# A change to a kernel

A Trainium2 kernel in raw Bass. Each change is traced through the code before it is run; then its result is given, and at the end why.

## The inputs

From the reference program:

~~~python
kernel_name = 'mk_xattn_ffn_d1_seqx_r8_cd3f0d'
~~~

The reference program's inputs, by name, type and shape:

~~~text
x: float32 [4, 256, 256]
itok_BxS_13_99985: int32 [4, 256]
ctx_2048: float32 [4, 256, 256]
L0_ffn_router_weight: float32 [16, 256]
L0_ffn_e_bias: float32 [16]
L0_ffn_w_up: float32 [16, 256, 128]
L0_ffn_w_down: float32 [16, 128, 256]
L0_ffn_shared_up: float32 [256, 512]
L0_ffn_shared_down: float32 [512, 256]
~~~

## The kernel

This version passes the check below.

~~~python
import concourse.bass as bass
from concourse import mybir
from contextlib import ExitStack
F32, F32R, BF16, I32 = mybir.dt.float32, mybir.dt.float32r, mybir.dt.bfloat16, mybir.dt.int32
ALU, ACT = mybir.AluOpType, mybir.ActivationFunctionType
AXX = mybir.AxisListType.X
P = 128
TOKENS, D = 1024, 256
KB = D // P
NT = TOKENS // P
CHUNKS, CT = 2, 4
CW = CT * P
E1, F1, VOCAB = 4, 256, 12500
PER_EXPERT = VOCAB // E1
E2, F2, K2 = 16, 128, 2
GROUPS, GE = 4, 4
SH = 512
SB = SH // P
EPS = 1e-5
OUT_PARTS = [(0, 1), (1, 3), (3, 5), (5, 7), (7, 8)]
X_PARTS = [(0, CT), (CT, NT)]
ROW = D + 2
SLOT_TILES = (K2 * TOKENS - E2) // P + E2
OUT_OF_BOUNDS = 4096
CONSTS = 18
NXS = 4
STEPS = CHUNKS * E1
NBLK = 2 * STEPS
NG = 8
FIRST = 5
UNROLL = 2 * NXS
MAIN = 3
AFTER = FIRST + MAIN * UNROLL
def build(nc, x, token_ids, ctx_w, router_w, e_bias, w_up, w_down, shared_up, shared_down, out):
    ctx = ExitStack()
    with ctx:
        def sb(name, shape, dt=F32):
            return ctx.enter_context(nc.sbuf_tensor(name, shape, dt))
        def sem(name):
            return ctx.enter_context(nc.semaphore(name))
        slots = nc.dram_tensor("slots", [SLOT_TILES * P, ROW], F32, kind="Internal").ap()
        routed = nc.dram_tensor("routed", [K2 * TOKENS, D], F32, kind="Internal").ap()
        X = sb("X", [P, NT, D])
        rows = sb("rows", [P, NT * K2 * ROW])
        rows_v = rows[:, :].rearrange("p (t k r) -> p t k r", t=NT, k=K2)
        back = rows[:, 0:NT * K2 * D].rearrange("p (t r) -> p t r", t=NT)
        XThi = sb("XThi", [P, KB, TOKENS], F32R)
        XTlo = sb("XTlo", [P, KB, TOKENS], F32R)
        ctx_raw = sb("ctx_raw", [P, E1 * KB, D])
        WThi = sb("WThi", [P, E1, KB, F1], F32R)
        WTlo = sb("WTlo", [P, E1, KB, F1], F32R)
        rw_raw = sb("rw_raw", [P, D])
        RWhi = sb("RWhi", [P, KB, P], F32R)
        RWlo = sb("RWlo", [P, KB, P], F32R)
        bias = sb("bias", [P, E2])
        su_raw = sb("su_raw", [P, KB, SH])
        SUhi = sb("SUhi", [P, KB, SH], F32R)
        SUlo = sb("SUlo", [P, KB, SH], F32R)
        sd_raw = sb("sd_raw", [P, SB, D])
        SDhi = sb("SDhi", [P, SB, D], F32R)
        SDlo = sb("SDlo", [P, SB, D], F32R)
        WU = sb("WU", [P, E2 * KB * F2])
        WD = sb("WD", [P, E2 * D])
        ids = sb("ids", [NT, P], I32)
        tile_code = sb("tile_code", [NT, P], BF16)
        code = sb("code", [P, TOKENS], BF16)
        sg = sb("sg", [P, 4, CW])
        sq = sb("sq", [P, 4, CW])
        act1 = sb("act1", [P, 4, CW])
        Ghi = sb("Ghi", [P, NG, CW], F32R)
        Glo = sb("Glo", [P, NG, CW], F32R)
        yTs = sb("yTs", [P, KB, CW])
        logits_T = yTs[0:E2]
        stats = sb("stats", [P, NT, 6])
        mv = sb("mv", [P, NT, 2])
        rstd = sb("rstd", [P, NT])
        shift = sb("shift", [P, NT])
        var = sb("var", [P, NT])
        minus_half_var = sb("minus_half_var", [P, NT])
        half_way = sb("half_way", [P, NT])
        guess = sb("guess", [P, NT], I32)
        XS = sb("XS", [P, NXS, ROW])
        meta = sb("meta", [P, SLOT_TILES * 2], I32)
        XST = sb("XST", [P, 2, D])
        R = sb("R", [P, 2, P])
        AT = sb("AT", [P, 2, P])
        Y = ctx_raw[:, 0:NXS, :]
        WU_now = ctx_raw[:, NXS:NXS + 2, :]
        WD_now = ctx_raw[:, NXS + 2:NXS + 4, :]
        dest = sb("dest", [P, NXS], I32)
        ident = sb("ident", [P, P])
        ident_b = sb("ident_b", [NT, NT], BF16)
        before = sb("before", [P, P], BF16)
        ones = sb("ones", [P, P], BF16)
        lower_group = sb("lower_group", [P, GROUPS, GROUPS])
        expert_no = sb("expert_no", [P, E2])
        starts = sb("starts", [P, NT])
        tile_no = sb("tile_no", [1, 32])
        pad_row = sb("pad_row", [P, ROW])
        ones_f = sb("ones_f", [P, E2])
        SC = sb("SC", [P, NT, E2])
        biased = sb("biased", [P, NT, E2])
        pairs = sb("pairs", [P, NT * GROUPS, 6])
        gscore = sb("gscore", [P, NT, GROUPS])
        beats = sb("beats", [P, NT, GROUPS, GROUPS])
        ties = sb("ties", [P, NT, GROUPS, GROUPS])
        grank = sb("grank", [P, NT, GROUPS])
        masked = sb("masked", [P, NT, E2])
        top = sb("top", [P, NT, 8])
        top_i = sb("top_i", [P, NT, 8], mybir.dt.uint32)
        cand = sb("cand", [P, K2, NT, E2])
        hit = sb("hit", [P, K2, NT, E2])
        chosen = sb("chosen", [P, NT, E2], BF16)
        pv = sb("pv", [P, K2, NT])
        psum_w = sb("psum_w", [P, NT])
        over = sb("over", [P, E2, NT])
        tiles_of = sb("tiles_of", [P, E2])
        ends = sb("ends", [P, E2 + 1])
        first, tiles_to = ends[:, 0:E2], ends[:, 1:E2 + 1]
        picked = sb("picked", [P, K2, NT, E2])
        place = sb("place", [P, NT, E2])
        spot = sb("spot", [P, K2, NT])
        spot_i = sb("spot_i", [P, K2, NT], I32)
        past = yTs[0:1, 0, :].rearrange("p (n e) -> p n e", e=E2)
        texp = sb("texp", [1, 32])
        texp_i = sb("texp_i", [1, 32], I32)
        misc = [ctx.enter_context(nc.psum_tensor(f"misc{i}", [P, CW], F32)) for i in range(2)]
        H = [ctx.enter_context(nc.psum_tensor(f"H{i}", [P, CW], F32)) for i in range(4)]
        YT = [ctx.enter_context(nc.psum_tensor(f"YT{i}", [P, CW], F32)) for i in range(2)]
        SD_BANKS = [YT[0], YT[1], misc[0], misc[1]]
        W_BANKS = [H[2], H[3], YT[0], YT[1]]
        x_in = [sem(f"x_in{part}") for part in range(len(X_PARTS))]
        ids_in, ctx_in, rw_in, bias_in = sem("ids_in"), [sem(f"ctx_in{h}") for h in range(2)], sem("rw_in"), sem("bias_in")
        su_in, sd_in, wu_in, wd_in = sem("su_in"), sem("sd_in"), sem("wu_in"), sem("wd_in")
        pads_out = sem("pads_out")
        consts = sem("consts")
        dve_chain = sem("dve_chain")
        normed = [sem(f"normed{n}") for n in range(2 * CHUNKS)]
        moved = sem("moved")
        hi_done = sem("hi_done")
        misc_free = sem("misc_free")
        encoded = sem("encoded")
        codes_ready = sem("codes_ready")
        codes_saved = sem("codes_saved")
        w_moved = sem("w_moved")
        whi_done = sem("whi_done")
        wlo_done = sem("wlo_done")
        shi_done = sem("shi_done")
        slo_done = sem("slo_done")
        stats_ready = sem("stats_ready")
        copied = sem("copied")
        h_ready = sem("h_ready")
        sq_done = sem("sq_done")
        act_ready = sem("act_ready")
        ghi_done, glo_done = sem("ghi_done"), sem("glo_done")
        y_done = sem("y_done")
        yT_saved = sem("yT_saved")
        logits_ready = sem("logits_ready")
        logits_saved = sem("logits_saved")
        scored = sem("scored")
        chosen_ready = sem("chosen_ready")
        spots_ready = sem("spots_ready")
        weighed = sem("weighed")
        texp_ready = sem("texp_ready")
        sd_ready = sem("sd_ready")
        sd_added = sem("sd_added")
        rows_out = sem("rows_out")
        xs_in = [sem(f"xs_in{b}") for b in range(NXS)]
        y_out = [sem(f"y_out{b}") for b in range(NXS)]
        xt_ready, xt_saved = sem("xt_ready"), sem("xt_saved")
        up_picked, down_picked = sem("up_picked"), sem("down_picked")
        up_ready, r_ready, a_ready = sem("up_ready"), sem("r_ready"), sem("a_ready")
        down_ready, y_saved = sem("down_ready"), sem("y_saved")
        meta_ready, dest_ready = sem("meta_ready"), sem("dest_ready")
        scatters_begun = sem("scatters_begun")
        back_in = [sem(f"back_in{q}") for q in range(len(OUT_PARTS))]
        out_ready = sem("out_ready")
        out_done = sem("out_done")
        U_X = [[0, 1], [2, 3]]
        U_RW = 4
        U_BACK = [[5, 6], [7, 8]]
        U_X2 = [[9, 10], [11, 12]]
        U_LOGITS = 13
        U_RANK = 14
        SPLITS = [0, 1, 2, 3, 4, 9, 10, 11, 12]
        def bank_of(u):
            if u in U_X2[0]:
                return H[U_X2[0].index(u)]
            return YT[U_X2[1].index(u)] if u in U_X2[1] else misc[u % 2]
        x_t = x.rearrange("b (s p) d -> p (b s) d", p=P)
        out_t = out.rearrange("b (s p) d -> p (b s) d", p=P)
        routed_t = routed.rearrange("(t p k) d -> p t (k d)", p=P, k=K2)
        slots_t = slots.rearrange("(n p) r -> n p r", p=P)
        block = ctx.enter_context(nc.Block())
        @block.sync
        def _(sp):
            for part, (t0, t1) in enumerate(X_PARTS):
                sp.dma_start(X[:, t0:t1, :], x_t[:, t0:t1, :]).then_inc(x_in[part], 16)
            sp.dma_start(ids[:], token_ids.rearrange("b (s p) -> (b s) p", p=P)).then_inc(ids_in, 16)
            sp.dma_start(su_raw[:], shared_up.rearrange("(k p) n -> p k n", p=P)).then_inc(su_in, 16)
            sp.dma_start(sd_raw[:], shared_down.rearrange("(k p) n -> p k n", p=P)).then_inc(sd_in, 16)
            sp.dma_start(WU[:].rearrange("p (e k f) -> p e k f", e=E2, k=KB),
                         w_up.rearrange("e (k p) f -> p e k f", p=P)).then_inc(wu_in, 16)
            sp.dma_start(WD[:].rearrange("p (e d) -> p e d", e=E2),
                         w_down.rearrange("e p d -> p e d")).then_inc(wd_in, 16)
            sp.wait_ge(rows_out, 16 * K2 * NT)
            def load(n, rows_of, b):
                if not (isinstance(n, int) and n < NXS):
                    sp.wait_ge(xt_ready, n - NXS + 1)
                    sp.wait_ge(meta_ready, n - NXS + 1)
                sp.dma_start(XS[:, b, :], rows_of).then_inc(xs_in[b], 16)
            for n in range(NXS):
                load(n, slots_t[n], n)
            with sp.Fori(1, SLOT_TILES // NXS) as i:
                for b in range(NXS):
                    load(NXS * i + b, slots[bass.ds(NXS * P * i + b * P, P), :], b)
            for n in range(SLOT_TILES // NXS * NXS, SLOT_TILES):
                load(n, slots_t[n], n % NXS)
            for b in range(NXS):
                sp.wait_ge(y_out[b], 16 * ((SLOT_TILES - 1 - b) // NXS + 1))
            for q, (t0, t1) in enumerate(OUT_PARTS):
                sp.dma_start(back[:, t0:t1, :], routed_t[:, t0:t1, :]).then_inc(back_in[q], 16)
            for q, (t0, t1) in enumerate(OUT_PARTS):
                sp.wait_ge(out_ready, q + 1)
                sp.dma_start(out_t[:, t0:t1, :], X[:, t0:t1, :]).then_inc(out_done, 16)
            sp.wait_ge(out_done, 16 * len(OUT_PARTS))
            sp.wait_ge(pads_out, 16)
        @block.gpsimd
        def _(pool):
            n = [0]
            def const(ins):
                n[0] += 1
                ins.then_inc(consts, 1)
            const(pool.memset(rw_raw[:], 0.0))
            const(pool.memset(ends[:, 0:1], 0.0))
            const(pool.memset(ident[:], 0.0))
            const(pool.memset(ident_b[:], 0.0))
            const(pool.memset(before[:], 1.0))
            const(pool.memset(lower_group[:], 1.0))
            const(pool.memset(pad_row[:], 0.0))
            const(pool.memset(ones[:], 1.0))
            const(pool.memset(ones_f[:], 1.0))
            pool.wait_ge(consts, n[0])
            const(pool.affine_select(out=ident[:], in_=ident[:], compare_op=ALU.not_equal, fill=1.0, base=0,
                                     pattern=[[-1, P]], channel_multiplier=1))
            const(pool.affine_select(out=ident_b[:], in_=ident_b[:], compare_op=ALU.not_equal, fill=1.0, base=0,
                                     pattern=[[-1, NT]], channel_multiplier=1))
            const(pool.affine_select(out=before[:], in_=before[:], compare_op=ALU.is_gt, fill=0.0, base=0,
                                     pattern=[[1, P]], channel_multiplier=-1))
            const(pool.affine_select(out=lower_group[:], in_=lower_group[:], compare_op=ALU.is_gt, fill=0.0,
                                     base=0, pattern=[[1, GROUPS], [-1, GROUPS]], channel_multiplier=0))
            const(pool.memset(pad_row[:, D + 1:D + 2].bitcast(I32), OUT_OF_BOUNDS))
            const(pool.iota(expert_no[:], pattern=[[1, E2]], base=0, channel_multiplier=0,
                            allow_small_or_imprecise_dtypes=True))
            const(pool.iota(starts[:], pattern=[[P, NT]], base=0, channel_multiplier=0,
                            allow_small_or_imprecise_dtypes=True))
            const(pool.iota(tile_no[:], pattern=[[1, 32]], base=0, channel_multiplier=0,
                            allow_small_or_imprecise_dtypes=True))
            const(pool.iota(rows_v[:, :, :, D + 1:D + 2].bitcast(I32),
                            pattern=[[K2 * P, NT], [1, K2], [0, 1]], base=0, channel_multiplier=K2))
            assert n[0] == CONSTS
            for k, (raw, hi, lo, landed) in enumerate(((su_raw, SUhi, SUlo, su_in), (sd_raw, SDhi, SDlo, sd_in))):
                pool.wait_ge(landed, 16)
                pool.tensor_copy(hi[:], raw[:]).then_inc(shi_done, 1)
                pool.wait_ge(shi_done, k + 1)
                pool.tensor_tensor(lo[:], raw[:], hi[:].bitcast(F32), ALU.subtract).then_inc(slo_done, 1)
            pool.wait_ge(consts, CONSTS)
            pool.wait_ge(wu_in, 16)
            pool.wait_ge(wd_in, 16)
            pool.dma_start(slots.rearrange("(n p) r -> p n r", p=P),
                           pad_row[:].unsqueeze(1).broadcast_to([P, SLOT_TILES, ROW])).then_inc(pads_out, 16)
            for t in range(NT):
                pool.wait_ge(normed[CHUNKS + t // CT], CT)
                pool.tensor_copy(rows_v[:, t, 1, 0:D], rows_v[:, t, 0, 0:D]).then_inc(copied, 1)
            pool.wait_ge(pads_out, 16)
            pool.wait_ge(weighed, K2)
            pool.wait_ge(spots_ready, 1)
            pool.wait_ge(copied, NT)
            for t in range(NT):
                for k in range(K2):
                    pool.indirect_dma_start(
                        slots, bass.IndirectOffsetOnAxis(ap=spot_i[:, k, t:t + 1], axis=0),
                        rows_v[:, t, k, :], None, bounds_check=SLOT_TILES * P - 1,
                        oob_is_err=False).then_inc(rows_out, 16)
            def scatter(b, n):
                pool.wait_ge(y_saved, n + 1)
                pool.wait_ge(dest_ready, n + 1)
                pool.sem_inc(scatters_begun, 1)
                pool.indirect_dma_start(
                    routed, bass.IndirectOffsetOnAxis(ap=dest[:, b:b + 1], axis=0),
                    Y[:, b, :], None, bounds_check=K2 * TOKENS - 1, oob_is_err=False).then_inc(y_out[b], 16)
            with pool.Fori(0, SLOT_TILES // NXS) as i:
                for b in range(NXS):
                    scatter(b, NXS * i + b)
            for n_ in range(SLOT_TILES // NXS * NXS, SLOT_TILES):
                scatter(n_ % NXS, n_)
        @block.tensor
        def _(pe):
            def use(u):
                if u in U_X2[1]:
                    pe.wait_ge(yT_saved, 4 * CHUNKS)
                elif u in U_X2[0]:
                    pe.wait_ge(sq_done, NBLK)
                elif u >= 2:
                    before_it = u - 2 if u < U_LOGITS else u - 6
                    pe.wait_ge(misc_free, before_it + 1)
                return bank_of(u)
            def transpose_x(c, kb, u, call):
                bank = use(u)
                pe.wait_ge(normed[call], CT)
                for j in range(CT):
                    last = pe.transpose(bank[:, j * P:(j + 1) * P],
                                        rows_v[:, c * CT + j, 0, kb * P:(kb + 1) * P], ident[:])
                last.then_inc(moved, 1)
            def spread_codes(c):
                pe.wait_ge(wlo_done, c + 1)
                for j in range(CT):
                    t = c * CT + j
                    last = pe.matmul(H[2 + c][:, j * P:(j + 1) * P], ident_b[:, t:t + 1].broadcast_to([NT, P]),
                                     tile_code[:], start=True, stop=True)
                last.then_inc(codes_ready, 1)
            def transpose_w(e):
                for kb in range(KB):
                    for ib in range(KB):
                        last = pe.transpose(W_BANKS[e][:, kb * F1 + ib * P:kb * F1 + (ib + 1) * P],
                                            ctx_raw[:, e * KB + ib, kb * P:(kb + 1) * P], ident[:])
                last.then_inc(w_moved, 1)
            def split_product(dst, pairs_of, sg_check=False):
                terms = [t for (ahi, alo, bhi, blo) in pairs_of for t in ((ahi, bhi), (ahi, blo), (alo, bhi))]
                for j, (a, b) in enumerate(terms):
                    last = pe.matmul(dst, a, b, start=(j == 0), stop=(j == len(terms) - 1))
                return last
            def hidden(s):
                c, e = divmod(s, E1)
                if e == 0:
                    for kb in range(KB):
                        u = SPLITS.index(U_X[c][kb]) + 1
                        pe.wait_ge(hi_done, u)
                        pe.wait_ge(misc_free, U_X[c][kb] + 1)
                pe.wait_ge(whi_done, e + 1)
                pe.wait_ge(wlo_done, e + 1)
                for b in range(2):
                    n = 2 * s + b
                    if n >= 4:
                        pe.wait_ge(sq_done, n - 3)
                    elif n >= 2:
                        pe.wait_ge(codes_saved, n - 1)
                    w = slice(b * P, (b + 1) * P)
                    cw = slice(c * CW, (c + 1) * CW)
                    split_product(H[n % 4][:], [(WThi[:, e, kb, w], WTlo[:, e, kb, w],
                                                 XThi[:, kb, cw], XTlo[:, kb, cw]) for kb in range(KB)]
                                  ).then_inc(h_ready, 1)
            def project(s):
                c, e = divmod(s, E1)
                if e == 0:
                    if c:
                        pe.wait_ge(yT_saved, 4 * c)
                    else:
                        pe.wait_ge(wlo_done, E1)
                for b in range(2):
                    n = 2 * s + b
                    pe.wait_ge(ghi_done, n + 1)
                    pe.wait_ge(glo_done, n + 1)
                    for db in range(KB):
                        w = slice(db * P, (db + 1) * P)
                        g = n % NG
                        terms = ((WThi, Ghi), (WThi, Glo), (WTlo, Ghi))
                        for j, (a, gg) in enumerate(terms):
                            last = pe.matmul(YT[db][:], a[:, e, b, w], gg[:, g, :],
                                             start=(e == 0 and b == 0 and j == 0),
                                             stop=(e == E1 - 1 and b == 1 and j == 2))
                last.then_inc(y_done, 1)
            def transpose_back(c):
                for half in range(2):
                    bank = use(U_BACK[c][half])
                    pe.wait_ge(yT_saved, 4 * c + 2 * half + 2)
                    for j in range(2):
                        for db in range(KB):
                            t = 2 * half + j
                            last = pe.transpose(bank[:, j * D + db * P:j * D + (db + 1) * P],
                                                yTs[:, db, t * P:(t + 1) * P], ident[:])
                    last.then_inc(moved, 1)
            def route(c):
                if c == 0:
                    pe.wait_ge(sq_done, NBLK)
                for u in (U_RW, U_X2[c][1]):
                    pe.wait_ge(hi_done, SPLITS.index(u) + 1)
                    pe.wait_ge(misc_free, u + 1)
                cw = slice(c * CW, (c + 1) * CW)
                split_product(H[2 + c][:], [(RWhi[:, kb, :], RWlo[:, kb, :], XThi[:, kb, cw], XTlo[:, kb, cw])
                                            for kb in range(KB)]).then_inc(logits_ready, 1)
            def route_back(c):
                bank = use(U_LOGITS) if c == 0 else bank_of(U_LOGITS)
                pe.wait_ge(logits_saved, c + 1)
                for j in range(CT):
                    t = c * CT + j
                    last = pe.transpose(bank[:, t * E2:(t + 1) * E2], logits_T[:, c, j * P:(j + 1) * P],
                                        ident[0:E2, 0:E2])
                if c == CHUNKS - 1:
                    last.then_inc(moved, 1)
            def shared_up_blocks(c, blocks):
                for ib in blocks:
                    n = NBLK + SB * c + ib
                    pe.wait_ge(slo_done, 1)
                    pe.wait_ge(misc_free, U_X2[0][1] + 1)
                    if n % 4 >= 2:
                        pe.wait_ge(logits_saved, CHUNKS)
                    pe.wait_ge(sq_done, n - 3)
                    w = slice(ib * P, (ib + 1) * P)
                    cw = slice(c * CW, (c + 1) * CW)
                    split_product(H[n % 4][:], [(SUhi[:, kb, w], SUlo[:, kb, w],
                                                 XThi[:, kb, cw], XTlo[:, kb, cw]) for kb in range(KB)]
                                  ).then_inc(h_ready, 1)
            def shared_down_tiles(c):
                pe.wait_ge(slo_done, 2)
                pe.wait_ge(misc_free, U_X2[1][1] + 1)
                pe.wait_ge(ghi_done, NBLK + SB * (c + 1))
                pe.wait_ge(glo_done, NBLK + SB * (c + 1))
                for j in range(CT):
                    t = c * CT + j
                    if t >= 4:
                        pe.wait_ge(sd_added, t - 3)
                    elif t >= 2:
                        pe.wait_ge(misc_free, U_RANK + 1)
                    tw = slice(j * P, (j + 1) * P)
                    g = [(NBLK + SB * c + ib) % NG for ib in range(SB)]
                    split_product(SD_BANKS[t % 4][:, 0:D], [(Ghi[:, g[ib], tw], Glo[:, g[ib], tw],
                                                       SDhi[:, ib, :], SDlo[:, ib, :]) for ib in range(SB)]
                                  ).then_inc(sd_ready, 1)
            pe.wait_ge(consts, CONSTS)
            pe.wait_ge(ctx_in[0], 16)
            transpose_w(0)
            transpose_w(1)
            pe.wait_ge(ctx_in[1], 16)
            transpose_w(2)
            for kb in range(KB):
                transpose_x(0, kb, U_X[0][kb], 0)
            pe.wait_ge(encoded, 1)
            for c in range(CHUNKS):
                spread_codes(c)
            transpose_w(3)
            hidden(0)
            hidden(1)
            hidden(2)
            for kb in range(KB):
                transpose_x(1, kb, U_X[1][kb], 1)
            project(0)
            hidden(3)
            project(1)
            bank = use(U_RW)
            pe.wait_ge(rw_in, 16)
            for kb in range(KB):
                last = pe.transpose(bank[:, kb * P:(kb + 1) * P], rw_raw[:, kb * P:(kb + 1) * P], ident[:])
            last.then_inc(moved, 1)
            hidden(4)
            project(2)
            hidden(5)
            project(3)
            hidden(6)
            transpose_back(0)
            project(4)
            hidden(7)
            project(5)
            project(6)
            project(7)
            transpose_back(1)
            for kb in range(KB):
                transpose_x(0, kb, U_X2[0][kb], 2)
            route(0)
            for kb in range(KB):
                transpose_x(1, kb, U_X2[1][kb], 3)
            route_back(0)
            shared_up_blocks(0, (0,))
            route(1)
            shared_up_blocks(0, (1,))
            route_back(1)
            shared_up_blocks(0, (2,))
            bank = use(U_RANK)
            pe.wait_ge(chosen_ready, 1)
            ranks = bank[:, 0:NT * E2]
            pe.matmul(ranks, before[:], chosen[:].rearrange("p t e -> p (t e)"), start=True, stop=False)
            for t in range(NT - 1):
                pe.matmul(bank[:, (t + 1) * E2:NT * E2].rearrange("p (t e) -> p t e", e=E2), ones[:],
                          chosen[:, t:t + 1, :].broadcast_to([P, NT - 1 - t, E2]),
                          start=False, stop=(t == NT - 2))
            for t in range(NT):
                last = pe.matmul(bank[:, NT * E2:(NT + 1) * E2], ones[:], chosen[:, t, :],
                                 start=(t == 0), stop=(t == NT - 1))
            last.then_inc(moved, 1)
            shared_up_blocks(0, (3,))
            shared_up_blocks(1, range(SB))
            shared_down_tiles(0)
            shared_down_tiles(1)
            def slot_transpose(base, k):
                n = base + k
                pe.wait_ge(xs_in[k % NXS], NXS * n + (16 - NXS * (k % NXS)))
                if not (isinstance(base, int) and n < 2):
                    pe.wait_ge(xt_saved, n - 1)
                for kb in range(KB):
                    last = pe.transpose(misc[k % 2][:, kb * P:(kb + 1) * P],
                                        XS[:, k % NXS, kb * P:(kb + 1) * P], ident[:])
                last.then_inc(xt_ready, 1)
            def slot_up(base, k):
                n = base + k
                pe.wait_ge(xt_saved, n + 1)
                pe.wait_ge(up_picked, n + 1)
                if not (isinstance(base, int) and n < 2):
                    pe.wait_ge(r_ready, n - 1)
                for kb in range(KB):
                    last = pe.matmul(H[k % 2][:, 0:P], WU_now[:, k % 2, kb * F2:(kb + 1) * F2],
                                     XST[:, k % 2, kb * P:(kb + 1) * P], start=(kb == 0), stop=(kb == KB - 1))
                last.then_inc(up_ready, 1)
            def slot_down(base, k):
                n = base + k
                pe.wait_ge(a_ready, n + 1)
                pe.wait_ge(down_picked, n + 1)
                if not (isinstance(base, int) and n < 2):
                    pe.wait_ge(y_saved, n - 1)
                pe.matmul(YT[k % 2][:, 0:D], AT[:, k % 2, :], WD_now[:, k % 2, :],
                          start=True, stop=True).then_inc(down_ready, 1)
            pe.wait_ge(misc_free, U_RANK + 1)
            pe.wait_ge(sd_added, NT)
            pe.wait_ge(sq_done, NBLK + CHUNKS * SB)
            def slot_step(base, k):
                at = (lambda m: 0 <= base + m < SLOT_TILES) if isinstance(base, int) else (lambda m: True)
                if at(k):
                    slot_up(base, k)
                if at(k - 1):
                    slot_down(base, k - 1)
                if at(k + 2):
                    slot_transpose(base, k + 2)
            slot_transpose(0, 0)
            slot_transpose(0, 1)
            for n in range(FIRST):
                slot_step(0, n)
            with pe.Fori(0, MAIN) as i:
                for k in range(FIRST, FIRST + UNROLL):
                    slot_step(UNROLL * i, k)
            for n in range(AFTER, SLOT_TILES + 1):
                slot_step(0, n)
        @block.scalar
        def _(act):
            for h in range(2):
                act.dma_start(ctx_raw[:, h * E1:(h + 1) * E1, :],
                              ctx_w.rearrange("e (b p) d -> p (e b) d", p=P)[:, h * E1:(h + 1) * E1, :]
                              ).then_inc(ctx_in[h], 16)
            act.wait_ge(consts, 1)
            act.dma_start(rw_raw[0:E2, :], router_w).then_inc(rw_in, 16)
            act.dma_start(bias[:], e_bias.rearrange("(o e) -> o e", o=1).broadcast_to([P, E2])
                          ).then_inc(bias_in, 16)
            def split_hi(u, dst):
                act.wait_ge(moved, u + 1)
                src = bank_of(u)[:]
                if len(dst.shape) == 3:
                    src = bank_of(u)[:, 0:dst.shape[1] * dst.shape[2]].rearrange("p (k n) -> p k n", k=dst.shape[1])
                nc.scalar.activation(dst, src, ACT.Copy).then_inc(hi_done, 1)
            def x_hi(c, uses):
                for kb in range(KB):
                    split_hi(uses[kb], XThi[:, kb, c * CW:(c + 1) * CW])
            def take(n, func):
                act.wait_ge(h_ready, n + 1)
                if n >= 4:
                    act.wait_ge(act_ready, n - 3)
                i = nc.scalar.activation(sg[:, n % 4, :], H[n % 4][:], func)
                if func == ACT.Relu:
                    i.then_inc(sq_done, 1)
                    return
                nc.scalar.activation(sq[:, n % 4, :], H[n % 4][:], ACT.Square).then_inc(sq_done, 1)
            def act_hi(n):
                act.wait_ge(act_ready, n + 1)
                if n >= NG:
                    act.wait_ge(y_done, (n - NG) // 2 + 1)
                nc.scalar.activation(Ghi[:, n % NG, :], act1[:, n % 4, :], ACT.Copy).then_inc(ghi_done, 1)
            def take_step(s):
                for b in range(2):
                    take(2 * s + b, ACT.Sigmoid)
            def hi_step(s):
                for b in range(2):
                    act_hi(2 * s + b)
            def save_y(c):
                act.wait_ge(y_done, E1 * (c + 1))
                if c:
                    act.wait_ge(moved, U_BACK[c - 1][1] + 1)
                for half in range(2):
                    w = slice(half * 2 * P, (half + 1) * 2 * P)
                    for db in range(KB):
                        nc.scalar.activation(yTs[:, db, w], YT[db][:, w], ACT.Copy).then_inc(yT_saved, 1)
            def apply_norm(call, tiles=CT):
                c = call % CHUNKS
                act.wait_ge(stats_ready, call + 1)
                for t in range(c * CT, c * CT + tiles):
                    nc.scalar.activation(rows_v[:, t, 0, 0:D], X[:, t, :], ACT.Identity, bias=shift[:, t:t + 1],
                                         scale=rstd[:, t:t + 1]).then_inc(normed[call], 1)
            def w_hi(e):
                act.wait_ge(w_moved, e + 1)
                nc.scalar.activation(WThi[:, e], W_BANKS[e][:].rearrange("p (k n) -> p k n", k=KB),
                                     ACT.Copy).then_inc(whi_done, 1)
            def save_logits(c):
                act.wait_ge(logits_ready, c + 1)
                act.wait_ge(moved, U_BACK[1][1] + 1)
                nc.scalar.activation(logits_T[:, c, :], H[2 + c][0:E2, :], ACT.Copy).then_inc(logits_saved, 1)
            def scores():
                act.wait_ge(moved, U_LOGITS + 1)
                nc.scalar.activation(SC[:], bank_of(U_LOGITS)[:, 0:NT * E2].rearrange("p (t e) -> p t e", e=E2),
                                     ACT.Sigmoid).then_inc(scored, 1)
            w_hi(0)
            w_hi(1)
            apply_norm(0, 2)
            x_hi(0, U_X[0])
            w_hi(2)
            for c in range(CHUNKS):
                act.wait_ge(codes_ready, c + 1)
                nc.scalar.activation(code[:, c * CW:(c + 1) * CW], H[2 + c][:], ACT.Copy).then_inc(codes_saved, 1)
            take_step(0)
            w_hi(3)
            apply_norm(1)
            hi_step(0)
            take_step(1)
            x_hi(1, U_X[1])
            hi_step(1)
            take_step(2)
            hi_step(2)
            take_step(3)
            split_hi(U_RW, RWhi[:])
            hi_step(3)
            take_step(4)
            take_step(5)
            hi_step(4)
            save_y(0)
            take_step(6)
            hi_step(5)
            hi_step(6)
            take_step(7)
            hi_step(7)
            save_y(1)
            x_hi(0, U_X2[0])
            apply_norm(3, 2)
            save_logits(0)
            x_hi(1, U_X2[1])
            take(NBLK, ACT.Relu)
            act_hi(NBLK)
            save_logits(1)
            scores()
            for ib in range(1, SB):
                take(NBLK + ib, ACT.Relu)
            for ib in range(1, SB):
                act_hi(NBLK + ib)
            for ib in range(SB):
                take(NBLK + SB + ib, ACT.Relu)
            for ib in range(SB):
                act_hi(NBLK + SB + ib)
            def slot_save_x(base, k):
                n = base + k
                act.wait_ge(xt_ready, n + 1)
                if not (isinstance(base, int) and n < 2):
                    act.wait_ge(up_ready, n - 1)
                nc.scalar.activation(XST[:, k % 2, :], misc[k % 2][:, 0:D], ACT.Copy).then_inc(xt_saved, 1)
            def slot_relu(base, k):
                n = base + k
                act.wait_ge(up_ready, n + 1)
                if not (isinstance(base, int) and n < 2):
                    act.wait_ge(a_ready, n - 1)
                nc.scalar.activation(R[:, k % 2, :], H[k % 2][:, 0:P], ACT.Relu).then_inc(r_ready, 1)
            def slot_save_y(base, k):
                n = base + k
                act.wait_ge(down_ready, n + 1)
                act.wait_ge(meta_ready, n + 1)
                if not (isinstance(base, int) and n < NXS):
                    act.wait_ge(y_out[k % NXS], NXS * n - NXS * (k % NXS))
                nc.scalar.activation(Y[:, k % NXS, :], YT[k % 2][:, 0:D], ACT.Copy,
                                     scale=meta[:, bass.ds(2 * n, 1)].bitcast(F32)).then_inc(y_saved, 1)
            def slot_step(base, k):
                at = (lambda m: 0 <= base + m < SLOT_TILES) if isinstance(base, int) else (lambda m: True)
                if at(k):
                    slot_relu(base, k)
                if at(k - 1):
                    slot_save_y(base, k - 1)
                if at(k + 2):
                    slot_save_x(base, k + 2)
            slot_save_x(0, 0)
            slot_save_x(0, 1)
            for n in range(FIRST):
                slot_step(0, n)
            with act.Fori(0, MAIN) as i:
                for k in range(FIRST, FIRST + UNROLL):
                    slot_step(UNROLL * i, k)
            for n in range(AFTER, SLOT_TILES + 1):
                slot_step(0, n)
        @block.vector
        def _(dve):
            chain = [0]
            def then(ins):
                chain[0] += 1
                ins.then_inc(dve_chain, 1)
                return chain[0]
            def after(count):
                dve.wait_ge(dve_chain, count)
            def settle():
                dve.wait_ge(dve_chain, chain[0])
            def link(ins):
                then(ins)
                settle()
            V = nc.vector
            def apply_norm(call, t):
                V.tensor_scalar(rows_v[:, t, 0, 0:D], X[:, t, :], mv[:, t, 0:1], rstd[:, t:t + 1], ALU.subtract,
                                ALU.mult).then_inc(normed[call], 1)
            def norm_stats(t):
                then(V.bn_stats(stats[:, t, :], X[:, t, :]))
            def norm_scale(c):
                settle()
                for t in range(c * CT, (c + 1) * CT):
                    then(V.bn_aggr(mv[:, t, :], stats[:, t, :]))
                settle()
                cs = slice(c * CT, (c + 1) * CT)
                y, z = rstd[:, cs], half_way[:, cs]
                then(V.tensor_scalar(minus_half_var[:, cs], mv[:, cs, 1], EPS, -0.5, ALU.add, ALU.mult))
                link(V.tensor_scalar(var[:, cs], mv[:, cs, 1], EPS, None, ALU.add))
                link(V.tensor_scalar(guess[:, cs], var[:, cs].bitcast(I32), 1, None, ALU.arith_shift_right))
                link(V.tensor_scalar(y.bitcast(I32), guess[:, cs], -1.0, float(0x5F3759DF), ALU.mult, ALU.add))
                link(V.tensor_tensor(var[:, cs], y, y, ALU.mult))
                link(V.tensor_tensor(var[:, cs], var[:, cs], minus_half_var[:, cs], ALU.mult))
                link(V.scalar_tensor_tensor(out=z, in0=var[:, cs], scalar=5 / 3, in1=var[:, cs], op0=ALU.add,
                                            op1=ALU.mult))
                link(V.scalar_tensor_tensor(out=z, in0=z, scalar=1.25, in1=y, op0=ALU.add, op1=ALU.mult))
                link(V.tensor_tensor(var[:, cs], z, z, ALU.mult))
                link(V.scalar_tensor_tensor(out=var[:, cs], in0=var[:, cs], scalar=3.375, in1=minus_half_var[:, cs],
                                            op0=ALU.mult, op1=ALU.mult))
                link(V.scalar_tensor_tensor(out=y, in0=var[:, cs], scalar=2.25, in1=z, op0=ALU.add, op1=ALU.mult))
                V.scalar_tensor_tensor(out=shift[:, cs], in0=mv[:, cs, 0], scalar=-1.0, in1=y, op0=ALU.mult,
                                       op1=ALU.mult).then_inc(stats_ready, 1)
            def w_lo(e):
                dve.wait_ge(whi_done, e + 1)
                V.tensor_tensor(WTlo[:, e], W_BANKS[e][:].rearrange("p (k n) -> p k n", k=KB),
                                WThi[:, e].bitcast(F32), ALU.subtract).then_inc(wlo_done, 1)
            def split_lo(u, hi, lo):
                dve.wait_ge(hi_done, SPLITS.index(u) + 1)
                src = bank_of(u)[:]
                if len(hi.shape) == 3:
                    src = bank_of(u)[:, 0:hi.shape[1] * hi.shape[2]].rearrange("p (k n) -> p k n", k=hi.shape[1])
                V.tensor_tensor(lo, src, hi.bitcast(F32), ALU.subtract).then_inc(misc_free, 1)
            def x_lo(c, uses):
                for kb in range(KB):
                    cw = slice(c * CW, (c + 1) * CW)
                    split_lo(uses[kb], XThi[:, kb, cw], XTlo[:, kb, cw])
            def encode():
                dve.wait_ge(ids_in, 16)
                link(V.tensor_scalar(tile_code[:], ids[:], float(PER_EXPERT), None, ALU.is_ge))
                for e in range(2, E1):
                    link(V.scalar_tensor_tensor(out=tile_code[:], in0=ids[:], scalar=float(e * PER_EXPERT),
                                                in1=tile_code[:], op0=ALU.is_ge, op1=ALU.add))
                dve.sem_inc(encoded, 1)
            def act_lo(n):
                dve.wait_ge(ghi_done, n + 1)
                if n >= NG:
                    dve.wait_ge(y_done, (n - NG) // 2 + 1)
                V.tensor_tensor(Glo[:, n % NG, :], act1[:, n % 4, :], Ghi[:, n % NG, :].bitcast(F32),
                                ALU.subtract).then_inc(glo_done, 1)
            def act_step(s):
                c, e = divmod(s, E1)
                cw = slice(c * CW, (c + 1) * CW)
                dve.wait_ge(codes_saved, c + 1)
                for b in range(2):
                    n = 2 * s + b
                    dve.wait_ge(sq_done, n + 1)
                    then(V.scalar_tensor_tensor(out=sg[:, n % 4, :], in0=code[:, cw], scalar=float(e),
                                                in1=sg[:, n % 4, :], op0=ALU.is_equal, op1=ALU.mult))
                settle()
                for b in range(2):
                    n = 2 * s + b
                    if n >= 4:
                        dve.wait_ge(ghi_done, n - 3)
                        dve.wait_ge(glo_done, n - 3)
                    V.tensor_tensor(act1[:, n % 4, :], sg[:, n % 4, :], sq[:, n % 4, :],
                                    ALU.mult).then_inc(act_ready, 1)
            def lo_step(s):
                for b in range(2):
                    act_lo(2 * s + b)
            def shared_act(n):
                dve.wait_ge(sq_done, n + 1)
                dve.wait_ge(ghi_done, n - 3)
                dve.wait_ge(glo_done, n - 3)
                V.tensor_tensor(act1[:, n % 4, :], sg[:, n % 4, :], sg[:, n % 4, :], ALU.mult).then_inc(act_ready, 1)
            def add_back(c):
                for half in range(2):
                    u = U_BACK[c][half]
                    t = c * CT + 2 * half
                    dve.wait_ge(moved, u + 1)
                    V.tensor_tensor(X[:, t:t + 2, :].rearrange("p t d -> p (t d)"), misc[u % 2][:],
                                    X[:, t:t + 2, :].rearrange("p t d -> p (t d)"), ALU.add).then_inc(misc_free, 1)
                dve.wait_ge(misc_free, U_BACK[c][1] + 1)
            def choose():
                dve.wait_ge(scored, 1)
                V.tensor_tensor(biased[:], SC[:], bias[:].unsqueeze(1).broadcast_to([P, NT, E2]),
                                ALU.add).then_inc(misc_free, 1)
                dve.wait_ge(misc_free, U_LOGITS + 1)
                s4 = biased[:].rearrange("p t (g e) -> p (t g) e", g=GROUPS)
                then(V.tensor_tensor(pairs[:, :, 0:3], s4[:, :, 0:3], s4[:, :, 1:4], ALU.add))
                then(V.tensor_tensor(pairs[:, :, 3:5], s4[:, :, 0:2], s4[:, :, 2:4], ALU.add))
                link(V.tensor_tensor(pairs[:, :, 5:6], s4[:, :, 0:1], s4[:, :, 3:4], ALU.add))
                link(V.tensor_reduce(gscore[:].rearrange("p t g -> p (t g)"), pairs[:], AXX, ALU.max))
                other = gscore[:].unsqueeze(2).broadcast_to([P, NT, GROUPS, GROUPS])
                own = gscore[:].unsqueeze(3).broadcast_to([P, NT, GROUPS, GROUPS])
                then(V.tensor_tensor(ties[:], other, own, ALU.is_equal))
                beaten = then(V.tensor_tensor(beats[:], other, own, ALU.is_gt))
                after(beaten - 1)
                link(V.tensor_tensor(ties[:], ties[:],
                                     lower_group[:].unsqueeze(1).broadcast_to([P, NT, GROUPS, GROUPS]), ALU.mult))
                link(V.tensor_tensor(beats[:], beats[:], ties[:], ALU.add))
                link(V.tensor_reduce(grank[:], beats[:], AXX, ALU.add))
                link(V.scalar_tensor_tensor(
                    out=masked[:].rearrange("p t (g e) -> p (t g) e", g=GROUPS),
                    in0=grank[:].rearrange("p t g -> p (t g)").unsqueeze(2).broadcast_to([P, NT * GROUPS, GE]),
                    scalar=2.0, in1=s4, op0=ALU.is_lt, op1=ALU.mult))
                link(V.tensor_scalar(masked[:], masked[:], 0.0, None, ALU.add))
                best = [then(V.max(top[:, t, :], masked[:, t, :])) for t in range(NT)]
                for t in range(NT):
                    after(best[t])
                    then(V.max_index(top_i[:, t, :], top[:, t, :], masked[:, t, :]))
                settle()
                for k in range(K2):
                    then(V.tensor_tensor(hit[:, k], expert_no[:].unsqueeze(1).broadcast_to([P, NT, E2]),
                                         top_i[:, :, k:k + 1].broadcast_to([P, NT, E2]), ALU.is_equal))
                settle()
                V.tensor_tensor(chosen[:], hit[:, 0], hit[:, 1], ALU.add).then_inc(chosen_ready, 1)
            def weigh_and_place():
                w = then(V.tensor_tensor(picked[:], hit[:], SC[:].unsqueeze(1).broadcast_to([P, K2, NT, E2]),
                                         ALU.mult))
                after(w)
                w = then(V.tensor_reduce(pv[:], picked[:], AXX, ALU.add))
                after(w)
                w = then(V.tensor_tensor(psum_w[:], pv[:, 0], pv[:, 1], ALU.add))
                rank_bank = bank_of(U_RANK)
                dve.wait_ge(moved, U_RANK + 1)
                s = then(V.tensor_tensor(over[:],
                                         rank_bank[:, NT * E2:(NT + 1) * E2].unsqueeze(2).broadcast_to([P, E2, NT]),
                                         starts[:].unsqueeze(1).broadcast_to([P, E2, NT]), ALU.is_gt))
                after(w)
                w = then(V.tensor_scalar(psum_w[:], psum_w[:], 1e-20, None, ALU.add))
                after(s)
                s = then(V.tensor_reduce(tiles_of[:], over[:], AXX, ALU.add))
                after(w)
                w = then(V.reciprocal(psum_w[:], psum_w[:]))
                after(s)
                s = then(V.tensor_tensor_scan(tiles_to, ones_f[:], tiles_of[:], 0.0, ALU.mult, ALU.add))
                after(w)
                for k in range(K2):
                    V.tensor_tensor(rows_v[:, :, k, D], pv[:, k], psum_w[:], ALU.mult).then_inc(weighed, 1)
                after(s)
                V.scalar_tensor_tensor(out=place[:], in0=first.unsqueeze(1).broadcast_to([P, NT, E2]),
                                       scalar=float(P), in1=rank_bank[:, 0:NT * E2].rearrange("p (t e) -> p t e", e=E2),
                                       op0=ALU.mult, op1=ALU.add).then_inc(misc_free, 1)
                dve.wait_ge(misc_free, U_RANK + 1)
                link(V.tensor_tensor(cand[:], hit[:], place[:].unsqueeze(1).broadcast_to([P, K2, NT, E2]), ALU.mult))
                link(V.tensor_reduce(spot[:], cand[:], AXX, ALU.add))
                V.tensor_copy(spot_i[:], spot[:]).then_inc(spots_ready, 1)
            dve.wait_ge(x_in[0], 16)
            for t in range(CT):
                norm_stats(t)
            norm_scale(0)
            for t in (2, 3):
                apply_norm(0, t)
            encode()
            w_lo(0)
            w_lo(1)
            x_lo(0, U_X[0])
            w_lo(2)
            dve.wait_ge(x_in[1], 16)
            for t in range(CT, NT):
                norm_stats(t)
            norm_scale(1)
            act_step(0)
            w_lo(3)
            lo_step(0)
            act_step(1)
            x_lo(1, U_X[1])
            lo_step(1)
            act_step(2)
            lo_step(2)
            act_step(3)
            split_lo(U_RW, RWhi[:], RWlo[:])
            lo_step(3)
            act_step(4)
            act_step(5)
            lo_step(4)
            add_back(0)
            act_step(6)
            lo_step(5)
            lo_step(6)
            act_step(7)
            norm_stats(0)
            norm_stats(1)
            lo_step(7)
            norm_stats(2)
            norm_stats(3)
            norm_scale(0)
            dve.wait_ge(bias_in, 16)
            dve.wait_ge(consts, CONSTS)
            for t in range(CT):
                apply_norm(2, t)
            add_back(1)
            for t in range(CT, NT):
                norm_stats(t)
            x_lo(0, U_X2[0])
            norm_scale(1)
            for t in (6, 7):
                apply_norm(3, t)
            x_lo(1, U_X2[1])
            shared_act(NBLK)
            act_lo(NBLK)
            choose()
            weigh_and_place()
            for n in range(NBLK + 1, NBLK + SB):
                shared_act(n)
            link(V.tensor_tensor(past, tiles_to[0:1].unsqueeze(1).broadcast_to([1, 32, E2]),
                                 tile_no[:].unsqueeze(2).broadcast_to([1, 32, E2]), ALU.is_le))
            link(V.tensor_reduce(texp[:], past, AXX, ALU.add))
            V.tensor_scalar(texp_i[:], texp[:], float(E2 - 1), None, ALU.min).then_inc(texp_ready, 1)
            def add_shared(t):
                dve.wait_ge(sd_ready, t + 1)
                V.tensor_tensor(X[:, t, :], SD_BANKS[t % 4][:, 0:D], X[:, t, :], ALU.add).then_inc(sd_added, 1)
            for n in range(NBLK + 1, NBLK + SB):
                act_lo(n)
            for n in range(NBLK + SB, NBLK + 2 * SB):
                shared_act(n)
            for t in range(2):
                add_shared(t)
            for n in range(NBLK + SB, NBLK + 2 * SB):
                act_lo(n)
            for t in range(2, NT):
                add_shared(t)
            def slot_meta(base, k):
                n = base + k
                dve.wait_ge(xs_in[k % NXS], NXS * n + (16 - NXS * (k % NXS)))
                V.tensor_copy(meta[:, bass.ds(2 * n, 2)], XS[:, k % NXS, D:D + 2].bitcast(I32)
                              ).then_inc(meta_ready, 1)
            def slot_act(base, k):
                n = base + k
                dve.wait_ge(r_ready, n + 1)
                if not (isinstance(base, int) and n < 2):
                    dve.wait_ge(down_ready, n - 1)
                V.tensor_tensor(AT[:, k % 2, :], R[:, k % 2, :], R[:, k % 2, :], ALU.mult).then_inc(a_ready, 1)
            def slot_dest(base, k):
                n = base + k
                dve.wait_ge(meta_ready, n + 1)
                if not (isinstance(base, int) and n < NXS):
                    dve.wait_ge(y_out[k % NXS], NXS * n - NXS * (k % NXS))
                V.tensor_copy(dest[:, k % NXS:k % NXS + 1], meta[:, bass.ds(2 * n + 1, 1)]).then_inc(dest_ready, 1)
            def experts(n, count):
                return nc.values_load_multi_w_load_instructions(
                    texp_i[0:1, bass.ds(n, count)], engines=[mybir.EngineType.DVE], min_val=0, max_val=E2 - 1,
                    skip_runtime_bounds_check_because="a count of experts, clamped to E2 - 1 where it is made")[1]
            def pick_up(base, k, e):
                n = base + k
                if not (isinstance(base, int) and n < 2):
                    dve.wait_ge(up_ready, n - 1)
                V.tensor_copy(WU_now[:, k % 2, :], WU[:, bass.ds(e * (KB * F2), KB * F2)]).then_inc(up_picked, 1)
            def pick_down(base, k, e):
                n = base + k
                if not (isinstance(base, int) and n < 2):
                    dve.wait_ge(down_ready, n - 1)
                V.tensor_copy(WD_now[:, k % 2, :], WD[:, bass.ds(e * D, D)]).then_inc(down_picked, 1)
            def slot_picks(base, k, e1, e2):
                at = (lambda m: 0 <= base + m < SLOT_TILES) if isinstance(base, int) else (lambda m: True)
                if at(k + 2):
                    pick_up(base, k + 2, e2)
                    slot_meta(base, k + 2)
                if at(k - 1):
                    slot_dest(base, k - 1)
                if at(k + 1):
                    pick_down(base, k + 1, e1)
            dve.wait_ge(wu_in, 16)
            dve.wait_ge(wd_in, 16)
            dve.wait_ge(texp_ready, 1)
            e = experts(0, FIRST + 2)
            for n in range(2):
                pick_up(0, n, e[n])
                slot_meta(0, n)
            pick_down(0, 0, e[0])
            for n in range(FIRST):
                slot_act(0, n)
                slot_picks(0, n, e[n + 1], e[n + 2])
            with dve.Fori(0, MAIN) as i:
                slot_act(UNROLL * i, FIRST)
                e = experts(UNROLL * i + (FIRST + 1), UNROLL + 1)
                for j in range(UNROLL):
                    if j:
                        slot_act(UNROLL * i, FIRST + j)
                    slot_picks(UNROLL * i, FIRST + j, e[j], e[j + 1])
            slot_act(0, AFTER)
            e = experts(AFTER + 1, SLOT_TILES - AFTER - 1) + (None, None, None)
            for n in range(AFTER, SLOT_TILES + 1):
                if AFTER < n < SLOT_TILES:
                    slot_act(0, n)
                slot_picks(0, n, e[n - AFTER], e[n - AFTER + 1])
            for q, (t0, t1) in enumerate(OUT_PARTS):
                tw = slice(t0, t1)
                dve.wait_ge(back_in[q], 16)
                link(V.tensor_tensor(X[:, tw, :], X[:, tw, :], back[:, tw, 0:D], ALU.add))
                V.tensor_tensor(X[:, tw, :], X[:, tw, :], back[:, tw, D:2 * D], ALU.add).then_inc(out_ready, 1)
_INS = ["x", "itok_BxS_13_99985", "ctx_2048", "L0_ffn_router_weight", "L0_ffn_e_bias", "L0_ffn_w_up",
        "L0_ffn_w_down", "L0_ffn_shared_up", "L0_ffn_shared_down"]
def kernel(**inputs):
    import numpy as _np
    import concourse.bacc as _bacc
    from concourse import mybir as _mybir
    from concourse.bass_utils import run_bass_kernel_spmd as _run
    nc = _bacc.Bacc("TRN2", target_bir_lowering=False, num_devices=1)
    arrays, args = {}, []
    for name in _INS:
        a = _np.ascontiguousarray(inputs[name])
        arrays[f"in_{name}"] = a
        args.append(nc.dram_tensor(f"in_{name}", a.shape, _mybir.dt.from_np(a.dtype), kind="ExternalInput").ap())
    args.append(nc.dram_tensor("out_0", (4, 256, 256), _mybir.dt.float32, kind="ExternalOutput").ap())
    build(nc, *args)
    r = _run(nc, [arrays], core_ids=[0])
    return r.results[0]["out_0"]
~~~

## The check

Each version is built for the chip and then run in the instruction-level simulator with its race detector on. The run must end, and the outputs must be finite and agree with the reference within bounds. A version can fail by a data race, a semaphore race, a deadlock, NaN or inf, wrong values, a read of memory that it has not written, or a refusal by the build. The simulator fills memory that was never written with NaN and refuses most reads of bytes that still belong to an earlier tile.

## Change 1, to the kernel above

~~~diff
--- before.py
+++ after.py
@@ -164,6 +164,7 @@
         texp_ready = sem("texp_ready")
         sd_ready = sem("sd_ready")
         sd_added = sem("sd_added")
+        scattered = sem("scattered")
         rows_out = sem("rows_out")
         xs_in = [sem(f"xs_in{b}") for b in range(NXS)]
         y_out = [sem(f"y_out{b}") for b in range(NXS)]
@@ -282,6 +283,7 @@
                         slots, bass.IndirectOffsetOnAxis(ap=spot_i[:, k, t:t + 1], axis=0),
                         rows_v[:, t, k, :], None, bounds_check=SLOT_TILES * P - 1,
                         oob_is_err=False).then_inc(rows_out, 16)
+            pool.sem_inc(scattered, 1)
             def scatter(b, n):
                 pool.wait_ge(y_saved, n + 1)
                 pool.wait_ge(dest_ready, n + 1)
@@ -418,6 +420,8 @@
                 pe.wait_ge(glo_done, NBLK + SB * (c + 1))
                 for j in range(CT):
                     t = c * CT + j
+                    if t == NT - 3:
+                        pe.wait_ge(scattered, 1)
                     if t >= 4:
                         pe.wait_ge(sd_added, t - 3)
                     elif t >= 2:
~~~

### Trace

1. The diff by hunk. Hunk 1 adds one semaphore, `scattered`. Hunk 2 adds `pool.sem_inc(scattered, 1)` on GpSimd, after the NT*K2 = 16 indirect DMAs into `slots` and before `def scatter`. Hunk 3 adds `if t == NT - 3: pe.wait_ge(scattered, 1)` in `shared_down_tiles`, ahead of the `sd_added` wait. No buffer, bank, shape or index changes.

2. Hunk 1, space. The list holds about 75 semaphores before the change: 2 for `x_in`, 4 for `normed`, 4 each for `xs_in` and `y_out`, 5 for `back_in`, and singles. One more makes about 76, against 256 per core. The name is defined before `block`, so both engine bodies see it, and no other `scattered` exists; `scatters_begun` is a separate name. Space and naming are fine.

3. Hunk 2, form. `pool.sem_inc(scatters_begun, 1)` in `scatter` and `dve.sem_inc(encoded, 1)` use the same call. The new one stands outside `pool.Fori`, so it runs once and the value goes 0 to 1. It marks issue and not completion of the DMAs. Does anyone take it as completion? The only waiter is PE at t = 5, whose matmuls read `Ghi`, `Glo`, `SDhi` and `SDlo`, none written by these DMAs. The loads from `slots` still stand behind `sp.wait_ge(rows_out, 16 * K2 * NT)`, which is unchanged.

4. Hunk 3, where it fires. NT = 8, so the test is t == 5. Call `shared_down_tiles(0)` has t = 0..3 and never meets it. Call 1 has t = 4, 5, 6, 7: t = 4 waits `sd_added` 1; t = 5 waits `scattered` 1, then `sd_added` 2; t = 6 waits 3; t = 7 waits 4. The new wait executes once, between two complete `split_product` groups, so no open accumulation in a bank is split. One increment meets one wait of 1, with no clear and no second incrementer.

5. Could the wait close a cycle? GpSimd must reach the `sem_inc`. Its waits, in order: `su_in` and `sd_in` with its own `shi_done`; `consts` 18; `wu_in` and `wd_in` from SP loads; `normed[2]` and `normed[3]` at 4; `pads_out` 16; `weighed` 2; `spots_ready` 1; `copied` 8. The first four kinds need only DMAs and GpSimd itself.

6. Normalisation. `normed[2]` takes four DVE `apply_norm(2, t)`. `normed[3]` takes ACT `apply_norm(3, 2)` for t = 4, 5 and DVE for t = 6, 7. PE itself waits on these in `transpose_x(0, .., 2)` and `transpose_x(1, .., 3)`, long before t = 5, so they are met by then.

7. `weighed` and `spots_ready`. Both come from `weigh_and_place`, which needs `dve.wait_ge(moved, U_RANK + 1)`. Its increment is on the last rank matmul, which PE issues before `shared_up_blocks(0, (3,))` and so before every `shared_down_tiles`. On DVE, `choose()` precedes it and needs `scored`, from ACT after `moved` for `U_LOGITS`, also earlier on PE. After these, DVE needs nothing from t = 5 to finish `spots_ready`.

8. Is there an indirect way back? PE at t = 4 needs `ghi_done` and `glo_done` at 16 + 8 = 24. DVE gives those `glo_done` by `act_lo` after `weigh_and_place` has been left, so `spots_ready` has already been issued on DVE when PE reaches t = 5. GpSimd does not wait for `sd_ready`, `sd_added`, `xt_ready` or `y_saved` before the `sem_inc`; the `y_saved` wait is in `scatter`, behind it. The graph stays acyclic.

9. What if the 16 DMAs stall on issue? Their sources are `rows_v` in SBUF and their target is `slots`; neither waits on PE. The rings drain independently, and the same DMAs were required by `rows_out` in any case.

10. Who is held up by the delay? DVE in `add_shared(5)` waits `sd_ready` 6, and PE's slot phase waits `sd_added` NT; both only come later. ACT enters `slot_save_x`, which waits `xt_ready`. SP waits `rows_out`, then its first four loads need no PE. No counter is read with an upper bound, so a later time breaks nothing.

11. Races: the change removes no wait and moves no access. Bank YT[1] at t = 5 is still guarded by `sd_added` 2, met when `add_shared(1)` has read it.

12. Weighing: the riskiest addition is the PE wait on GpSimd, a possible deadlock. It is closed by `last.then_inc(moved, 1)` on the rank matmuls, which precede it on PE and supply all that GpSimd needs from PE. The numerics are untouched. The forecast is a pass, with a little added delay.

Verdict before the run: it passes the check (chance of passing: 96 in 100).

### Result

The version passed the check.

## Why change 1 passed

A near version failed with a semaphore race:

~~~text
SemaphoreRace: PE (I-877) waits for semaphore $147 rows_out >= 224, which can be met by Pool (I-204) (incremented it to 16), Pool (I-207) (incremented it to 32), Pool (I-210) (incremented it to 48), Pool (I-213) (incremented it to 64), Pool (I-216) (incremented it to 80), Pool (I-219) (incremented it to 96), Pool (I-222) (incremented it to 112), Pool (I-225) (incremented it to 128), Pool (I-228) (incremented it to 144), Pool (I-231) (incremented it to 160), Pool (I-234) (incremented it to 176), Pool (I-237) (incremented it to 192), Pool (I-240) (incremented it to 208), Pool (I-243) (incremented it to 224) and also by Pool (I-210) (incremented it to 48), Pool (I-213) (incremented it to 64), P [cut]
~~~

From that version to this one:

~~~diff
--- before.py
+++ after.py
@@ -165,4 +165,5 @@
         sd_ready = sem("sd_ready")
         sd_added = sem("sd_added")
+        scattered = sem("scattered")
         rows_out = sem("rows_out")
         xs_in = [sem(f"xs_in{b}") for b in range(NXS)]
@@ -283,4 +284,5 @@
                         rows_v[:, t, k, :], None, bounds_check=SLOT_TILES * P - 1,
                         oob_is_err=False).then_inc(rows_out, 16)
+            pool.sem_inc(scattered, 1)
             def scatter(b, n):
                 pool.wait_ge(y_saved, n + 1)
@@ -420,5 +422,5 @@
                     t = c * CT + j
                     if t == NT - 3:
-                        pe.wait_ge(rows_out, 16 * (K2 * NT - 2))
+                        pe.wait_ge(scattered, 1)
                     if t >= 4:
                         pe.wait_ge(sd_added, t - 3)
~~~

The easiest break was the new PE wait at t = 5. It could have closed a cycle, or been met by more than one set of increments.

`pool.sem_inc(scattered, 1)` runs once, outside `pool.Fori`, and `pe.wait_ge(scattered, 1)` is the only wait on it, so exactly one increment can meet it. GpSimd reaches that line without needing t = 5. The rank matmuls with `last.then_inc(moved, 1)` precede `shared_down_tiles` on PE, and `weighed` and `spots_ready` follow from them.

The near version waited for `rows_out` at 16 * (16 - 2) = 224 of a final 256. The message says this value can be met by the first fourteen DMAs, up to I-243, and also by a set starting at I-210; the rest is cut. DMAs on one queue need not finish in issue order, as the DMA skill page says, so this partial count names no particular DMAs. The message and the page agree on the rule that decides the case. SP's `sp.wait_ge(rows_out, 16 * K2 * NT)` asks for all 256, so only the full set meets it.

The passing wait claims only that the DMAs were issued. That is enough, because the t = 5 matmuls read nothing that they write.

The trace in hindsight. Steps 4, 7 and 8 decided it: one increment against one wait, and no path from t = 5 back to GpSimd's `sem_inc`. Step 3 rightly separated issue from completion.

Step 5 is false in "The first four kinds need only DMAs and GpSimd itself". In its own list the fourth kind is `normed[2]` and `normed[3]`, which DVE and ACT increment; only the first three fit. The list also leaves out GpSimd's first wait, `pool.wait_ge(consts, n[0])` at 9, which its own memsets meet. Step 6 then handles `normed` properly, so the conclusion stands.

Step 2 leaves the two `ctx_in` semaphores out of its groups and so counts them among the singles, but its total holds. The recount gives 75 semaphores before the change and 76 after, and `glo_done` 16 + 8 = 24. The pass settles the doubt about a deadlock in the simulator; a chip was not run.

To carry over. When a wait on DMA progress is added, check whether its value is the full total of the DMAs that may be in flight on that semaphore, or whether each increment it leaves out is ordered after the wait or after the increments it counts. If a separate issue marker is used instead, check that the waiter needs no landed data and that the marker's engine reaches the marker without needing that wait or anything behind it.
